# A change to a kernel

A Trainium2 kernel in Tile for eight cores. Each change is traced through the code before it is run; then its result is given, and at the end why.

## The inputs

From the reference program:

~~~python
kernel_name = 'mk_audio_tower_d1_tok_audfeat2048_r4_40c506'
~~~

The reference program's inputs, by name, type and shape, before any split over the cores:

~~~text
x: bfloat16 [64, 4096, 1]
L0_tok_W: bfloat16 [512, 128]
L0_tok_b: bfloat16 [512]
L0_attn_Wq: bfloat16 [3, 512, 512]
L0_attn_Wk: bfloat16 [3, 512, 512]
L0_attn_Wv: bfloat16 [3, 512, 512]
L0_attn_fc_w: bfloat16 [512, 512]
L0_attn_fc_b: bfloat16 [512]
L0_ffn_gate_w: bfloat16 [512, 8]
L0_ffn_w1: bfloat16 [8, 512, 448]
L0_ffn_w2: bfloat16 [8, 448, 512]
L0_ffn_w3: bfloat16 [8, 512, 448]
L0_ffn_sw1: bfloat16 [512, 448]
L0_ffn_sw2: bfloat16 [448, 512]
L0_ffn_sw3: bfloat16 [512, 448]
L0_ffn_expert_bias: bfloat16 [8]
~~~

## The kernel

This version passes the check below.

~~~python
from contextlib import ExitStack
import ml_dtypes
import numpy as np
from concourse import bass, mybir
from concourse.libnrt import get_dma_mask_from_physical
from concourse.libnrt import ArmIdentity
F32 = mybir.dt.float32
BF = mybir.dt.bfloat16
F16 = mybir.dt.float16
AF = mybir.ActivationFunctionType
ALU = mybir.AluOpType
AX = mybir.AxisListType
I32 = mybir.dt.int32
D = 512
NB = 8
NT = 63
T = NB * NT
TP = 2 * NT
NJ = T // TP
PIECES = [
    (0, 0, D // 2), (0, D // 2, D), (1, 0, D), (2, 0, D), (3, D // 2, D), (3, 0, D // 2)
]
H = 3
E = 8
HID = 448
EPS = 1e-5
DENSE = 2
SLOTS = {2: (0, 128, 0, 0), 3: (128, 128, 1, 0), 4: (256, 96, 2, 0), 5: (352, 64, 3, 0), 6: (416, 64, 3, 64)}
NS = 480
ROWS = (128, 128, 96, 128)
def input_shard_spec():
    return {"x": (("core_a", "core_b", "hbm"), None, None)}
def _consts():
    n = 128
    ident = np.eye(n)
    tri = np.triu(np.ones((n, n)), 1)
    ones = np.ones((n, n))
    ca = np.concatenate([ident, tri, ones], axis=1).astype(np.float16)
    iota = np.broadcast_to(np.arange(n)[None, :], (n, n)).astype(np.float16)
    owner = np.zeros((4, n))
    slot = np.zeros((n, 4))
    caps = np.where(np.arange(E) < DENSE, 1e9, 0.0)
    for p, (_, w, g, q) in SLOTS.items():
        owner[g, q : q + w] = p
        slot[q : q + w, g] = np.arange(w)
        caps[p] = w
    rows = np.concatenate([np.repeat(np.arange(DENSE)[:, None], n, 1), owner]).reshape(1, -1)
    rowsel = np.zeros((E, E, n))
    for e in range(E):
        rowsel[e, e, :] = 1
    rowsel = np.concatenate([rowsel.reshape(E, -1), np.repeat(rows, E, 0)], 1).astype(np.float16)
    blk = np.arange(TP) // NT
    per = [np.arange(E, 0, -1), np.arange(E), caps]
    per = [np.broadcast_to(a[None, :], (n, E)) for a in per]
    f32 = np.concatenate([slot, *per], axis=1).astype(np.float32)
    blocks = np.where(blk[:, None] == blk[None, :], 0.0, -1e30)
    bf = ml_dtypes.bfloat16
    return ca, iota, rowsel, f32, blocks.astype(bf)
def _ranks():
    by_rank = {}
    for k in range(512):
        a = ArmIdentity(k, n=512)
        by_rank[a.node_id_4, a.logical] = a.pa
    return by_rank
def kernel(tc, ins, outs):
    nc = tc.nc
    v = nc.vector
    x = ins["x"]
    out = outs[0]
    names = ("ca", "iota", "rowsel", "cf", "blocks")
    cnp = dict(zip(names, _consts()))
    cdr = {k: nc.inline_tensor(a, name=k + "_d") for k, a in cnp.items()}
    groups = [list(range(8))]
    by_rank = _ranks()
    outf = out[:, :, :].rearrange("(r a) n f -> r (a n) f", r=8)
    with (
        tc.sbuf_pool(name="const", bufs=1) as cp,
        tc.sbuf_pool(name="wts", bufs=1) as wp,
        tc.sbuf_pool(name="act", bufs=1) as ap_,
        tc.sbuf_pool(name="sm", bufs=4) as sm,
        tc.psum_pool(name="acc", bufs=1) as pacc,
        tc.psum_pool(name="pw", bufs=4) as pw,
        ExitStack() as es,
    ):
        def psum(shape, dt=F32):
            return pw.tile(shape, dt, name="pw", tag="w")
        dts = {"ca": F16, "iota": F16, "rowsel": F16, "cf": F32}
        cs = {k: cp.tile(list(cnp[k].shape), dts[k], name=k) for k in dts}
        ident = cs["ca"][:, 0:128]
        tri = cs["ca"][:, 128:256]
        ones = cs["ca"][:, 256:384]
        iota = cs["iota"]
        rowsel = cs["rowsel"][:, 0 : E * 128].rearrange("p (e n) -> p e n", e=E)
        owner = cs["rowsel"][:, E * 128 :]
        c32 = cs["cf"]
        identb = cp.tile([128, 128], BF, name="identb")
        onesb = cp.tile([1, 128], BF, name="onesb")
        blocks = cp.tile([128, TP], BF, name="blocks")
        mhalf = cp.tile([128, 1], F32, name="mhalf")
        v.memset(mhalf[:], -0.5)
        gw = cp.tile([128, 4, E], BF, name="gw")
        ebias = cp.tile([128, E], BF, name="ebias")
        acc = [pacc.tile([128, D], F32, name=f"acc{j}") for j in range(NJ)]
        x2 = ap_.tile([TP, NJ, D], F16, name="x2")
        hS = ap_.tile([128, 4, T], BF, name="hS")
        x2T = ap_.tile([128, 4, T], F16, name="x2T")
        def acc_add(j, lhsT, rhs, cols=slice(0, D), to=None, start=False):
            nc.tensor.matmul(
                (acc[j] if to is None else to)[0 : lhsT.shape[-1], cols], lhsT, rhs,
                start=start, stop=True, skip_group_check=True,
            )
        def stats(js, neg):
            n = len(js)
            st = sm.tile([TP, n, 6], F32, name="bst", tag="bst")
            mv = sm.tile([TP, n, 2], F32, name="bmv", tag="bmv")
            rs = sm.tile([TP, n, 1], F32, name="brs", tag="brs")
            for i, j in enumerate(js):
                v.bn_stats(st[:, i, :], acc[j][0:TP, :])
            for i in range(n):
                v.bn_aggr(mv[:, i, :], st[:, i, :])
            v.tensor_scalar(mv[:, :, 1:2], mv[:, :, 1:2], EPS, None, op0=ALU.add)
            half = mhalf[0:TP, :].unsqueeze(1).to_broadcast([TP, n, 1])
            nc.gpsimd.tensor_tensor(rs[:], mv[:, :, 1:2], half, op=ALU.pow)
            res = []
            for i, j in enumerate(js):
                nm = None
                if j in neg:
                    nm = sm.tile([TP, 1], F32, name="bnm", tag="bnm")
                    nc.gpsimd.tensor_scalar(
                        nm[:], mv[:, i, 0:1], rs[:, i, :], -1.0, op0=ALU.mult, op1=ALU.mult
                    )
                res.append((mv[:, i, :], rs[:, i, :], nm))
            return res
        def normalize(dst, j, mv, rs, nm):
            if nm is None:
                v.tensor_scalar(
                    dst[0:TP, j, :], acc[j][0:TP, :], mv[:, 0:1], rs,
                    op0=ALU.subtract, op1=ALU.mult,
                )
            else:
                nc.scalar.activation(
                    dst[0:TP, j, :], acc[j][0:TP, :], AF.Identity, bias=nm[:], scale=rs
                )
        guA = wp.tile([128, E, 4, 2 * HID], BF, name="guA")
        gu_s = wp.tile([128, 4, 2 * HID], BF, name="gu_s")
        dn_s = wp.tile([128, 4, D], BF, name="dn_s")
        def load_expert(gu, dn, w1, w3, w2):
            return [
                nc.sync.dma_start(out=gu[:, :, 0:HID], in_=w1),
                nc.sync.dma_start(out=gu[:, :, HID:512], in_=w3[:, :, 384:448]),
                nc.sync.dma_start(out=gu[:, :, 512:896], in_=w3[:, :, 0:384]),
                nc.sync.dma_start(out=dn[:, 0:3, :], in_=w2[0]),
                nc.sync.dma_start(out=dn[0:64, 3, :], in_=w2[1]),
            ]
        def behind(ins, dmas):
            for d in dmas:
                tc.add_manual_dep(
                    d.ins, ins.ins.name,
                    mybir.DependencyInfo(mybir.DependencyClass.Sync, mybir.DependencyReason.DATA),
                    reason="loads behind the exchanges",
                )
        def expert_src(e):
            if isinstance(e, int) and e < 0:
                w1, w3, w2 = (ins[f"L0_ffn_sw{k}"][:, :].unsqueeze(0) for k in (1, 3, 2))
            else:
                w1, w3, w2 = (ins[f"L0_ffn_w{k}"][bass.ds(e, 1)] for k in (1, 3, 2))
            up = [w.rearrange("o (p c) n -> p (o c) n", c=4) for w in (w1, w3)]
            return (
                *up,
                (
                    w2[:, 0:384, :].rearrange("o (c p) n -> p (o c) n", p=128),
                    w2[:, 384:448, :].rearrange("o p n -> p (o n)"),
                ),
            )
        with tc.sbuf_pool(name="att", bufs=2, side="right") as at:
            bias = at.tile([1, 2, D], BF, name="bias", bufs=1)
            early = ExitStack()
            ea = early.enter_context(tc.sbuf_pool(name="early", bufs=1))
            gm0 = at.tile([128, 8, 1, 2, 128], F16, name="gm0", bufs=1)
            gm = at.tile([128, 8, 2, 2, 128], F16, name="gm", bufs=1)
            gg = at.tile([128, 8, 3, 2, 128], F16, name="gg", bufs=1)
            gm0send = ea.tile([128, 1, 2, 128], F16, name="gm0send", bufs=1)
            gmsend = ea.tile([128, 2, 2, 128], F16, name="gmsend", bufs=1)
            ggsend = ea.tile([128, 3, 2, 128], F16, name="ggsend", bufs=1)
            patchT = ea.tile([128, T + 2], BF, name="patchT", bufs=1)
            tokwT = ea.tile([128, D], BF, name="tokwT", bufs=1)
            xn = ea.tile([TP, NJ, D], F16, name="xn", bufs=1)
            xnT = at.tile([128, 4, T], F16, name="xnT", bufs=1)
            rr = "(p c) e -> p c e"
            with tc.collective(replica_groups=groups, shared_outs=[gm0[:], gm[:], gg[:]], sems=3) as cc:
                xseg = ea.tile([128, NJ, 128], BF, name="xseg", bufs=1)
                tokw = ea.tile([128, 4, 128], BF, name="tokw", bufs=1)
                xa = x[:, :, :]
                v.memset(xseg[96:128, NJ - 1, :], 0)
                nc.sync.dma_start(
                    out=xseg[:, 0:3, :],
                    in_=bass.AP(xa.tensor, 0, [[64, 128], [64 * 128, 3], [1, 128]]),
                )
                nc.scalar.dma_start(
                    out=xseg[0:127, 3, :],
                    in_=bass.AP(xa.tensor, 3 * 64 * 128, [[64, 127], [1, 128]]),
                )
                nc.sync.dma_start(
                    out=tokw[:], in_=ins["L0_tok_W"][:, :].rearrange("(c p) k -> p c k", p=128)
                )
                nc.scalar.dma_start(out=cs["ca"][:], in_=cdr["ca"][:, :])
                nc.scalar.dma_start(out=bias[:, 0, :], in_=ins["L0_tok_b"][:].unsqueeze(0))
                nc.scalar.dma_start(out=bias[:, 1, :], in_=ins["L0_attn_fc_b"][:].unsqueeze(0))
                pid = nc.sync.partition_id()
                pa = nc.sync.snap((pid // 4) * 256)
                pb = nc.sync.snap((pid % 4) * 128)
                wqs = [ea.tile([128, 4, 256], BF, name=f"wqs{h}", bufs=1) for h in range(3)]
                wvs = [ea.tile([128, 4, 256], BF, name=f"wvs{h}", bufs=1) for h in range(3)]
                wks = [ea.tile([128, 4, 128], BF, name=f"wks{h}", bufs=1) for h in range(3)]
                fcs = ea.tile([128, D], BF, name="fcs", bufs=1)
                for h in range(3):
                    nc.sync.dma_start(
                        out=wqs[h][:],
                        in_=ins["L0_attn_Wq"][h].rearrange(rr, c=4)[:, :, bass.ds(pa, 256)],
                    )
                    nc.sync.dma_start(
                        out=wks[h][:],
                        in_=ins["L0_attn_Wk"][h].rearrange(rr, c=4)[:, :, bass.ds(pb, 128)],
                    )
                nc.sync.dma_start(out=fcs[:], in_=ins["L0_attn_fc_w"][bass.ds(pb, 128), :])
                for h in range(3):
                    nc.sync.dma_start(
                        out=wvs[h][:],
                        in_=ins["L0_attn_Wv"][h].rearrange(rr, c=4)[:, :, bass.ds(pa, 256)],
                    )
                idle = ea.tile([128, D], BF, name="idle", bufs=1)
                v.memset(idle[:], 0)
                pidle = psum([128, D])
                def warm(n):
                    nc.tensor.matmul(pidle[:, 0:n], idle[:, 0:128], idle[:, 0:n], start=True, stop=True)
                for i in range(6):
                    warm(D)
                v.memset(patchT[:, T:], 0)
                v.tensor_copy(identb[:], ident)
                v.tensor_copy(onesb[:], ones[0:1, :])
                def part_mm(lw, rw):
                    p = psum([128, 2, 128])
                    for i in range(2):
                        for dc in range(4):
                            nc.tensor.matmul(
                                p[:, i, :], lw[:, dc, i * 128 : (i + 1) * 128], rw[:, dc, :],
                                start=dc == 0, stop=dc == 3,
                            )
                    return p
                def part(dst, lw, rw, scale=1.0):
                    return nc.scalar.mul(dst, part_mm(lw, rw)[:], scale)
                def gather(k, dst, src):
                    return cc.remote_dma_broadcast_einops(
                        dst[:].rearrange("p r a b c -> p r (a b c)"),
                        src[:].rearrange("p a b c -> p (a b c)"),
                        remote_sem=cc.sems[k], repeat="R p f -> S p R f",
                    )
                def token(j):
                    nc.tensor.matmul(
                        acc[j][:], patchT[:, j * TP : j * TP + 128], tokwT[:], start=False, stop=True
                    )
                def token_bias(j):
                    nc.tensor.matmul(acc[j][:], onesb[:], bias[:, 0, :], start=True, stop=False)
                def turn_xn(j):
                    p = psum([128, 4, TP], F16)
                    for c in range(4):
                        nc.tensor.transpose(
                            p[:, c, :], xn[:, j, c * 128 : (c + 1) * 128], ident[0:TP, 0:TP]
                        )
                    (v.tensor_copy if j % 2 else nc.scalar.copy)(
                        xnT[:, :, j * TP : (j + 1) * TP], p[:]
                    )
                ET = mybir.EngineType
                with tc.manual_schedule(engines={ET.PE, ET.DVE, ET.Activation, ET.Pool}):
                    pt = psum([128, NJ, 128], BF)
                    for j in range(NJ):
                        nc.tensor.transpose(pt[:, j, :], xseg[:, j, :], identb[:])
                    v.tensor_copy(
                        patchT[:, 0:T].rearrange("p (b n) -> p b n", n=NT),
                        pt[:].rearrange("p j (b n) -> p (j b) n", n=64)[:, :, 0:NT],
                    )
                    warm(192)
                    pt2 = psum([128, 4, 128], BF)
                    for c in range(4):
                        nc.tensor.transpose(pt2[:, c, :], tokw[:, c, :], identb[:])
                    nc.scalar.copy(tokwT[:], pt2[:].rearrange("p c f -> p (c f)"))
                    warm(192)
                    for j in range(NJ):
                        token_bias(j)
                        token(j)
                    sent = part(gm0send[:, 0], wqs[0], wks[0])
                    behind(sent, [
                        nc.sync.dma_start(out=blocks[0:TP, :], in_=cdr["blocks"][:, :]),
                    ])
                    st = stats([0, 1], [0])
                    inc0 = gather(0, gm0, gm0send)
                    st += stats([2, 3], [2])
                    normalize(xn, 0, *st[0])
                    normalize(xn, 1, *st[1])
                    part(gmsend[:, 0], wqs[1], wks[1])
                    p2 = part_mm(wqs[2], wks[2])
                    turn_xn(0)
                    turn_xn(1)
                    fcT = ea.tile([128, 4, 128], BF, name="fcT", bufs=1)
                    p = psum([128, 4, 128], BF)
                    for dc in range(4):
                        nc.tensor.transpose(p[:, dc, :], fcs[:, dc::4], identb[:])
                    nc.scalar.copy(fcT[:], p[:])
                    normalize(xn, 2, *st[2])
                    normalize(xn, 3, *st[3])
                    nc.scalar.copy(gmsend[:, 1], p2[:])
                    inc1 = gather(1, gm, gmsend)
                    for j in range(2):
                        acc_add(j, onesb[:, 0:TP], bias[:, 1, :])
                    part(ggsend[:, 0], wvs[0], fcT, 1.0 / H)
                    turn_xn(3)
                    turn_xn(2)
                    for j in range(2, NJ):
                        acc_add(j, onesb[:, 0:TP], bias[:, 1, :])
                    part(ggsend[:, 1], wvs[1], fcT, 1.0 / H)
                    sent = part(ggsend[:, 2], wvs[2], fcT, 1.0 / H)
                    inc2 = gather(2, gg, ggsend)
                scale = 1.0 / float(np.sqrt(np.float32(D)))
                def Mw(h, ec, c):
                    g, i = (gm, h - 1) if h else (gm0, 0)
                    return g[:, (ec // 2) * 4 + c, i, ec % 2, :]
                def Gw(h, ec):
                    a = (ec // 2) * 4
                    return gg[:, a : a + 4, h, ec % 2, :]
                def scores(h):
                    QT = at.tile([128, 4, T], F16, name="QT")
                    for c in range(4):
                        p = psum([128, T])
                        for ec in range(4):
                            nc.tensor.matmul(
                                p[:], Mw(h, ec, c), xnT[:, ec, :], start=ec == 0, stop=ec == 3
                            )
                        v.tensor_scalar(QT[:, c, :], p[:], scale, None, op0=ALU.mult)
                    s = psum([TP, NJ, TP])
                    for j in range(NJ):
                        js = slice(j * TP, (j + 1) * TP)
                        for ec in range(4):
                            nc.tensor.matmul(
                                s[:, j, :], xnT[:, ec, js], QT[:, ec, js],
                                start=ec == 0, stop=ec == 3,
                            )
                    sp = s
                    s = at.tile([TP, NJ, TP], F32, name="sm")
                    v.tensor_tensor(
                        s[:], sp[:], blocks[0:TP, :].unsqueeze(1).to_broadcast([TP, NJ, TP]),
                        op=ALU.add,
                    )
                    nmx = sm.tile([TP, NJ], F32, name="nmx", tag="nmx")
                    den = sm.tile([TP, NJ], F32, name="den", tag="den")
                    v.tensor_reduce(nmx[:], s[:], axis=AX.X, op=ALU.max, negate=True)
                    w = at.tile([TP, NJ, TP], F16, name="w")
                    for j in range(NJ):
                        nc.scalar.activation(
                            w[:, j, :], s[:, j, :], AF.Exp, bias=nmx[:, j : j + 1],
                            accum_out=den[:, j : j + 1],
                        )
                    rec = sm.tile([TP, NJ], F32, name="rec", tag="rec")
                    v.reciprocal(rec[:], den[:])
                    return w, rec
                def values(heads, done=None, before=None, after=None):
                    V = {h: at.tile([TP, NJ, D], F16, name="V") for h, _ in heads}
                    steps = [(j, h, wr) for j in range(NJ) for h, wr in heads]
                    def add(i):
                        j, h, (w, _) = steps[i]
                        acc_add(j, w[:, j, :], V[h][:, j, :])
                        if done and h == heads[-1][0]:
                            done(j)
                    for i, (j, h, (_, rec)) in enumerate(steps):
                        if before:
                            before(i)
                        p = psum([TP, D])
                        for ec in range(4):
                            nc.tensor.matmul(
                                p[:].rearrange("p (a b) -> p a b", a=4),
                                xnT[:, ec, j * TP : (j + 1) * TP], Gw(h, ec),
                                start=ec == 0, stop=ec == 3,
                            )
                        nc.scalar.mul(V[h][:, j, :], p[:], rec[:, j : j + 1])
                        if i:
                            add(i - 1)
                        if after:
                            after(i)
                    add(len(steps) - 1)
                cc.wait_inc(cc.sems[0], inc0, acquire=[gm0[:]])
                wr0 = scores(0)
                cc.wait_inc(cc.sems[1], inc1, acquire=[gm[:]])
                wr1 = scores(1)
                cc.wait_inc(cc.sems[2], inc2, acquire=[gg[:]])
            behind(sent, [
                nc.sync.dma_start(out=cs[nm][:], in_=cdr[nm][:, :]) for nm in ("iota", "rowsel", "cf")
            ])
            behind(sent, [
                nc.sync.dma_start(
                    out=gw[:], in_=ins["L0_ffn_gate_w"][:, :].rearrange("(p c) e -> p c e", c=4)
                ),
                nc.sync.dma_start(
                    out=ebias[:], in_=ins["L0_ffn_expert_bias"][:].partition_broadcast(128)
                ),
            ])
            early.close()
            wd = es.enter_context(tc.sbuf_pool(name="wts2", bufs=1, reuse_waits="tile"))
            dnA = wd.tile([128, E, 4, D], BF, name="dnA")
            behind(sent, load_expert(gu_s, dn_s, *expert_src(-1)))
            for e in range(E):
                behind(sent, load_expert(guA[:, e], dnA[:, e], *expert_src(e)))
            values([(0, wr0)])
            wr2 = scores(2)
            def turn(j):
                p = psum([128, 4, TP], F16)
                for c in range(4):
                    nc.tensor.transpose(p[:, c, :], x2[:, j, c::4], ident[0:TP, 0:TP])
                return (v.tensor_copy if j == 3 else nc.scalar.copy)(
                    x2T[:, :, j * TP : (j + 1) * TP], p[:]
                )
            lgs = []
            def gate(j):
                if not lgs:
                    bank = psum([128, 2, 2 * TP])
                    lgs.append(bank[0:TP, 1, 0 : NJ * E].rearrange("p (j e) -> p j e", j=NJ))
                    lgs.append(bank[:, 0, :])
                lg = lgs[0]
                for c in range(4):
                    nc.tensor.matmul(
                        lg[:, j, :], x2T[:, c, j * TP : (j + 1) * TP], gw[:, c, :],
                        start=c == 0, stop=c == 3,
                    )
            order = es.enter_context(ExitStack())
            def fix_order(i):
                if i == 4:
                    order.enter_context(
                        tc.manual_schedule(engines={ET.PE, ET.DVE, ET.Activation, ET.Pool})
                    )
            last = []
            def done(j):
                st = stats([j], ())[0]
                if j < NJ - 1:
                    normalize(x2, j, *st)
                else:
                    last.append(st)
            values(
                [(1, wr1), (2, wr2)], done, fix_order, lambda i: (i in (6, 7) and turn(i - 6), i == 7 and gate(0))
            )
        with (
            tc.sbuf_pool(name="ffn", bufs=2, side="right", reuse_waits="tile") as fp,
        ):
            def hidden(i, gu, xin, dst, lo=0, hi=T, exp_table=False, later=None, between=None, bank=None):
                w = hi - lo
                two = psum([128, 2, w]) if 2 * w <= 512 and i < 3 else None
                def chunk(m):
                    if bank is not None:
                        p = bank
                    else:
                        p = psum([128, w]) if two is None else two[:, m // 4, :]
                    for c in range(4):
                        nc.tensor.matmul(
                            p[:, 0:w], gu(c, m), xin[:, c, lo:hi], start=c == 0, stop=c == 3
                        )
                    return p
                n = 64 if i == 3 else 128
                g = chunk(i)
                if between:
                    between()
                u = g[64:128, :] if i == 3 else chunk(4 + i)[:, 0:w]
                if exp_table:
                    th = fp.tile([128, hi - lo], F32, name="th", tag="th", bufs=3)
                    gg = fp.tile([128, T], BF, name="sg", tag="sg", bufs=3)[:, 0 : hi - lo]
                    act = lambda: nc.scalar.activation(th[0:n, :], g[0:n, :], AF.Tanh, scale=0.5)
                    if later is None:
                        act()
                    else:
                        later.append(act)
                    steps = [
                        lambda: v.scalar_tensor_tensor(
                            gg[0:n, :], th[0:n, :], 1.0, g[0:n, :], op0=ALU.add, op1=ALU.mult
                        ),
                        lambda: v.scalar_tensor_tensor(
                            dst[0:n, i, lo:hi], gg[0:n, :], 0.5, u, op0=ALU.mult, op1=ALU.mult
                        ),
                    ]
                    if later is None:
                        for f in steps:
                            f()
                    else:
                        later.extend(steps)
                    return
                sg = fp.tile([128, T], BF, name="sg", tag="sg", bufs=3)
                nc.scalar.activation(sg[0:n, lo:hi], g[0:n, :], AF.Silu)
                if later is None:
                    v.tensor_tensor(dst[0:n, i, lo:hi], u, sg[0:n, lo:hi], op=ALU.mult)
                else:
                    later.append(
                        lambda: v.tensor_tensor(
                            dst[0:n, i, lo:hi], u, sg[0:n, lo:hi], op=ALU.mult
                        )
                    )
            def rows_down(j, h, dn, cols=slice(0, D), to=None, ks=range(4)):
                for k in ks:
                    n = 64 if k == 3 else 128
                    acc_add(
                        j, h[0:n, k, j * TP : (j + 1) * TP], dn(n, k, cols), cols, to,
                        to is not None and k == 0,
                    )
            def shared_hidden(i, lo, hi, **how):
                hidden(i, lambda c, m: gu_s[:, c, m * 128 : (m + 1) * 128], x2T, hS, lo, hi, **how)
            def shared_down(j, ks=range(4)):
                rows_down(j, hS, lambda n, k, cols: dn_s[0:n, k, cols], ks=ks)
            R = [TP, NJ, E]
            def rt(nm, shape=R, dt=F32):
                return sm.tile(shape, dt, name=nm, tag=nm, bufs=1)
            desc8 = c32[0:TP, 4 : 4 + E]
            eidx = c32[0:TP, 12 : 12 + E]
            caps = c32[0:TP, 20 : 20 + E]
            def first_half(i, **how):
                shared_hidden(i, 0, 2 * TP, exp_table=True, **how)
            first_half(0)
            normalize(x2, NJ - 1, *last[0])
            turn(2)
            gate(1)
            first_half(1)
            post3, post2, post0 = [], [], []
            first_half(3, later=post3, bank=lgs[1])
            gate(2)
            first_half(2, later=post2, between=lambda: turn(3))
            gate(3)
            shared_hidden(0, 2 * TP, T, exp_table=True, later=post0)
            lg = lgs[0]
            def bc(a):
                return a.unsqueeze(2).to_broadcast(R)
            nmx, den, rec = (rt(n, [TP, NJ]) for n in ("rmx", "rden", "rrec"))
            ex, sc, tt, top = (rt(n) for n in ("ex", "sc", "tt", "top"))
            v.tensor_reduce(nmx[:], lg[:], axis=AX.X, op=ALU.max, negate=True)
            for j in range(NJ):
                nc.scalar.activation(
                    ex[:, j, :], lg[:, j, :], AF.Exp, bias=nmx[:, j : j + 1],
                    accum_out=den[:, j : j + 1],
                )
            post = post3 + post2 + post0
            for i in (0, 3, 6):
                post[i]()
            v.reciprocal(rec[:], den[:])
            post[1]()
            v.tensor_tensor(sc[:], ex[:], bc(rec[:]), op=ALU.mult)
            post[2]()
            v.tensor_tensor(tt[:], sc[:], ebias[0:TP].unsqueeze(1).to_broadcast(R), op=ALU.add)
            post[4]()
            ix = rt("ix", R, mybir.dt.uint32)
            ixf = rt("ixf", [TP, NJ, 2])
            for j in range(NJ):
                v.max(out=top[:, j, :], in_=tt[:, j, :])
            for j in range(NJ):
                v.max_index(out=ix[:, j, :], in_max=top[:, j, :], in_values=tt[:, j, :])
            post[5]()
            v.tensor_copy(ixf[:], ix[:, :, 0:2])
            post[7]()
            sels = [rt(f"s{k}") for k in range(2)]
            for k in range(2):
                v.tensor_tensor(
                    sels[k][:], eidx.unsqueeze(1).to_broadcast(R), bc(ixf[:, :, k]), op=ALU.is_equal
                )
            selb = rt("selb", R, F16)
            v.tensor_tensor(selb[:], sels[0][:], sels[1][:], op=ALU.add)
            scm16 = rt("scm16", R, F16)
            v.tensor_tensor(scm16[:], sc[:], selb[:], op=ALU.mult)
            post[8]()
            scm = rt("scm")
            nc.gpsimd.tensor_tensor(scm[:], sc[:], selb[:], op=ALU.mult)
            shared_hidden(1, 2 * TP, T)
            shared_down(0, (0, 1))
            shared_down(1, (0, 1))
            late_mult = []
            shared_hidden(2, 2 * TP, T, later=late_mult)
            shared_down(0, (3, 2))
            ct = psum([TP, E])
            for j in range(NJ):
                nc.tensor.matmul(
                    ct[:], ones[0:TP, 0:TP], selb[:, j, :], start=j == 0, stop=j == NJ - 1
                )
            RS = [TP, E, E]
            key = rt("key", [TP, E])
            gt = rt("gt", RS)
            pos = rt("pos", [TP, E])
            oh = rt("oh", RS)
            v.scalar_tensor_tensor(key[:], ct[:], 8.0, desc8, op0=ALU.mult, op1=ALU.add)
            v.tensor_tensor(
                gt[:], key[:].unsqueeze(1).to_broadcast(RS), key[:].unsqueeze(2).to_broadcast(RS),
                op=ALU.is_gt,
            )
            v.tensor_reduce(pos[:], gt[:], axis=AX.X, op=ALU.add)
            cts = rt("cts", [TP, 1, E])
            v.tensor_copy(cts[:, 0, :], ct[:])
            posd = rt("posd", [E, E])
            posc = rt("posc", [E, 1])
            v.scalar_tensor_tensor(
                posd[:], pos[0:E, :], 1.0, ident[0:E, 0:E], op0=ALU.mult, op1=ALU.mult,
                accum_out=posc[:],
            )
            own = rt("own", [E, (DENSE + 4) * 128], F16)
            def owners(lo, hi):
                lo, hi = lo * 128, hi * 128
                v.tensor_scalar(own[:, lo:hi], owner[:, lo:hi], posc[:], None, op0=ALU.is_equal)
            owners(0, DENSE)
            def rank_rows(src):
                prT = psum([E, NJ, TP], F16)
                for j in range(NJ):
                    nc.tensor.transpose(prT[:, j, :], src[:, j, :], ident[0:TP, 0:TP])
                rT = fp.tile([E, T], F16, name="rT", tag="rT")
                nc.scalar.copy(rT[:], prT[:].rearrange("e j n -> e (j n)"))
                return rT
            def row(k, rT, sel=None):
                p = psum([128, T])
                lhsT = own[:, k * 128 : (k + 1) * 128] if sel is None else sel
                nc.tensor.matmul(p[:], lhsT, rT[:], start=True, stop=True)
                return p
            shared_down(1, (3, 2))
            scT = rank_rows(scm16)
            shared_hidden(3, 2 * TP, T, later=late_mult)
            v.tensor_tensor(
                oh[:], pos[:].unsqueeze(1).to_broadcast(RS), eidx.unsqueeze(2).to_broadcast(RS),
                op=ALU.is_equal,
            )
            def by_size(nm, src, n, eng):
                tmp = rt(nm + "t", [TP, n, E, E])
                o = rt(nm, [TP, n, E])
                for a in range(n):
                    eng.tensor_tensor(
                        tmp[:, a], src[:, a, :].unsqueeze(1).to_broadcast(RS), oh[:], op=ALU.mult
                    )
                def finish():
                    v.tensor_reduce(o[:], tmp[:], axis=AX.X, op=ALU.add)
                    return o
                return finish() if eng is v else finish
            idxp = by_size("idxp", eidx.unsqueeze(1), 1, v)
            idxi = rt("idxi", [1, E], I32)
            v.tensor_copy(idxi[:], idxp[0:1, 0, :])
            for f in late_mult:
                f()
            class Dense:
                def __init__(self, p, srow, tag="hD", bufs=2):
                    self.p = p
                    sb = fp.tile([128, T], F16, name="sb", tag="sb")
                    nc.scalar.copy(sb[:], srow[:])
                    self.xs = fp.tile([128, 4, T], F16, name="xs", tag="xs")
                    for c in range(4):
                        v.tensor_tensor(self.xs[:, c, :], x2T[:, c, :], sb[:], op=ALU.mult)
                    self.h = fp.tile([128, 4, T], BF, name=tag, tag=tag, bufs=bufs)
                def expert(self):
                    p = self.p
                    at = bass.ds(p, 1) if isinstance(p, int) else p
                    self.e = nc.tensor.value_load(idxi[0:1, at], min_val=0, max_val=E - 1)
                    return self
                def hidden(self, i):
                    def gu(c, m):
                        w = guA[:, bass.ds(self.e, 1), c, m * 128 : (m + 1) * 128]
                        return w.rearrange("p o n -> p (o n)")
                    hidden(i, gu, self.xs, self.h)
                def down(self, j, cols=slice(0, D), to=None):
                    def dn(n, k, cols):
                        return dnA[0:n, bass.ds(self.e, 1), k, cols].rearrange("p o n -> p (o n)")
                    rows_down(j, self.h, dn, cols, to)
            d0 = Dense(0, row(0, scT))
            r1 = row(1, scT)
            shared_down(2)
            rk = psum([TP, NJ, E])
            nc.tensor.matmul(
                rk[:].rearrange("p j e -> p (j e)"), tri[0:TP, 0:TP],
                selb[:].rearrange("p j e -> p (j e)"), start=True, stop=False,
            )
            for j in range(NJ - 1):
                n = NJ - 1 - j
                nc.tensor.matmul(
                    rk[:, j + 1 :, :], ones[0:TP, 0:TP],
                    selb[:, j, :].unsqueeze(1).to_broadcast([TP, n, E]),
                    start=False, stop=(j == NJ - 2),
                )
            rm = rt("rm")
            rm16 = rt("rm16", R, F16)
            v.scalar_tensor_tensor(rm[:], rk[:], 1.0, selb[:], op0=ALU.add, op1=ALU.mult)
            v.tensor_scalar(rm[:], rm[:], -1.0, None, op0=ALU.add)
            v.tensor_copy(rm16[:], rm[:])
            shared_down(3)
            d0.expert()
            wx = [
                (fp.tile([128, 4, 2 * HID], BF, name=f"gu{i}", bufs=1),
                 fp.tile([128, 4, D], BF, name=f"dn{i}", bufs=1))
                for i in range(3)
            ] + [(gu_s, dn_s)]
            own_w = {}
            def reload(i):
                p = list(SLOTS)[i]
                e = nc.sync.value_load(idxi[0:1, p : p + 1], min_val=0, max_val=E - 1)
                own_w[p] = wx[i]
                load_expert(*own_w[p], *expert_src(e))
            for i in range(4):
                reload(i)
            scB = by_size("scB", scm, NJ, nc.gpsimd)
            rmB = by_size("rmB", rm, NJ, nc.gpsimd)
            d0.hidden(0)
            d1 = Dense(1, r1)
            owners(DENSE, DENSE + 4)
            rT = rank_rows(rm16)
            d0.hidden(1)
            scB, rmB = scB(), rmB()
            d0.hidden(2)
            PT = []
            def combiner(g):
                r = fp.tile([128, T], F16, name="sb", tag="sb")
                nc.scalar.copy(r[:], row(DENSE + g, rT)[:])
                PT.append(fp.tile([128, T], BF, name=f"PT{g}", tag=f"PT{g}", bufs=1))
                v.tensor_scalar(PT[g][:], r[:], c32[:, g : g + 1], None, op0=ALU.is_equal)
            PA = fp.tile([TP, NJ, NS], F16, name="PA", bufs=1)
            def dispatcher(j, eng):
                for p, (s0, w, _, _) in SLOTS.items():
                    eng.tensor_scalar(
                        PA[:, j, s0 : s0 + w], iota[0:TP, 0:w], rmB[:, j, p : p + 1],
                        scB[:, j, p : p + 1], op0=ALU.is_equal, op1=ALU.mult,
                    )
            dispatcher(2, nc.gpsimd)
            dispatcher(3, nc.gpsimd)
            d0.hidden(3)
            dispatcher(0, v)
            d1.expert()
            d1.hidden(0)
            combiner(0)
            dispatcher(1, v)
            d1.hidden(1)
            combiner(1)
            cp_ = by_size("cp", cts, 1, v)
            over = rt("over", [1, E])
            overm = rt("overm", [1, 1])
            overi = rt("overi", [1, E + 3], I32)
            overp = rt("overp", [1, 2, E])
            overl = rt("overl", [1, 2])
            v.tensor_tensor(over[:], cp_[0:1, 0, :], caps[0:1], op=ALU.subtract)
            v.tensor_reduce(overm[:], over[:], axis=AX.X, op=ALU.max)
            v.tensor_scalar(overi[:, E : E + 1], overm[:], 0.0, None, op0=ALU.is_gt)
            v.tensor_scalar(over[:], over[:], 0.0, None, op0=ALU.is_gt)
            v.tensor_tensor(overp[:, 0, :], over[:], desc8[0:1], op=ALU.mult)
            v.scalar_tensor_tensor(
                overp[:, 1, :], eidx[0:1], 1.0, over[:], op0=ALU.add, op1=ALU.mult
            )
            v.tensor_reduce(overl[:], overp[:], axis=AX.X, op=ALU.max)
            v.tensor_scalar(
                overi[:, E + 1 : E + 2], overl[:, 0:1], -1.0, float(E), op0=ALU.mult, op1=ALU.add
            )
            v.tensor_copy(overi[:, E + 2 : E + 3], overl[:, 1:2])
            d1.hidden(2)
            combiner(2)
            d1.hidden(3)
            combiner(3)
            d0.down(0)
            d0.down(1)
            order.close()
            anyover = nc.values_load(overi[0:1, E : E + 1], min_val=0, max_val=1)
            with tc.If(anyover > 0):
                caps4 = caps.unsqueeze(1).to_broadcast(R)
                late = rt("late")
                late16 = rt("late16", R, F16)
                v.tensor_tensor(late[:], rmB[:], caps4, op=ALU.is_ge)
                v.tensor_tensor(late16[:], late[:], scB[:], op=ALU.mult)
                lT = rank_rows(late16)
                lo, hi = (
                    nc.values_load(overi[0:1, E + k : E + k + 1], min_val=0, max_val=E - 2 + k)
                    for k in (1, 2)
                )
                with tc.For_i(lo, hi) as p:
                    p = nc.s_assert_within(
                        p, DENSE, E - 1, skip_runtime_bounds_check_because="lo <= p < hi <= E"
                    )
                    sel = rowsel[0:E, bass.ds(p, 1), :].rearrange("e o n -> e (o n)")
                    d = Dense(bass.ds(p, 1), row(0, lT, sel), "hO", 1).expert()
                    for i in range(4):
                        d.hidden(i)
                    for j in range(NJ):
                        d.down(j)
            flat = guA[:].rearrange("p e c n -> p (e c n)")
            ob = flat[0:TP, 0 : NJ * D].rearrange("p (j f) -> p j f", j=NJ)
            used = NJ * D
            recv = []
            for _, lo, hi in PIECES:
                n = 7 * (hi - lo)
                recv.append(flat[:, used : used + n].rearrange("p (r f) -> p r f", r=7))
                used += n
            for i in range(len(SLOTS) - len(wx)):
                gu = flat[:, used : used + 8 * HID].rearrange("p (c n) -> p c n", c=4)
                dn = flat[:, used + 8 * HID : used + 8 * HID + 4 * D]
                wx.append((gu, dn.rearrange("p (c n) -> p c n", c=4)))
                used += 8 * HID + 4 * D
                reload(len(wx) - 1)
            xgA = fp.tile([128, 4, NS], F16, name="xgA", bufs=1)
            for c in range(4):
                p = psum([128, NS])
                for j in range(NJ):
                    nc.tensor.matmul(
                        p[:], x2[:, j, c::4], PA[:, j, :], start=j == 0, stop=j == NJ - 1
                    )
                (nc.scalar.copy if c % 2 else v.tensor_copy)(xgA[:, c, :], p[:])
            YA = {}
            def slots_hidden(p):
                s0, w, _, _ = SLOTS[p]
                gu = own_w[p][0]
                if w > 64:
                    G = [psum([128, 4, w]), psum([128, 3, w])]
                else:
                    both = psum([128, 7, w])
                    G = [both[:, 0:4, :], both[:, 4:7, :]]
                for m in range(7):
                    for c in range(4):
                        nc.tensor.matmul(
                            G[m // 4][:, m % 4, :], gu[:, c, m * 128 : (m + 1) * 128],
                            xgA[:, c, s0 : s0 + w], start=c == 0, stop=c == 3,
                        )
                sg = fp.tile([128, 4, w], BF, name="sgA", tag="sgA")
                nc.scalar.activation(sg[:], G[0][:], AF.Silu)
                h = fp.tile([128, 4, w], BF, name="hA", tag="hA")
                v.tensor_tensor(h[:, 0:3, :], G[1][:], sg[:, 0:3, :], op=ALU.mult)
                v.tensor_tensor(h[0:64, 3, :], G[0][64:128, 3, :], sg[0:64, 3, :], op=ALU.mult)
                return h
            def slots_down(p, h):
                _, w, g, q = SLOTS[p]
                if q == 0:
                    YA[g] = fp.tile([128, D], BF, name="YA", tag="YA", bufs=4)
                y = psum([128, D])
                for k in range(4):
                    n = 64 if k == 3 else 128
                    nc.tensor.matmul(
                        y[q : q + w, :], h[0:n, k, :], own_w[p][1][0:n, k, :],
                        start=k == 0, stop=k == 3,
                    )
                nc.scalar.copy(YA[g][q : q + w, :], y[q : q + w, :])
            def combine(j, cols=slice(0, D), to=None):
                for g, n in enumerate(ROWS):
                    acc_add(j, PT[g][0:n, j * TP : (j + 1) * TP], YA[g][0:n, cols], cols, to)
            with tc.collective(replica_groups=groups, shared_outs=recv, sems=len(PIECES)) as cc:
                prev = None
                for p in SLOTS:
                    h = slots_hidden(p)
                    if prev:
                        slots_down(*prev)
                    prev = p, h
                slots_down(*prev)
                for i, (j, lo, hi) in enumerate(PIECES):
                    eng = nc.scalar.copy if i % 2 else v.tensor_copy
                    dst = ob[:, j, lo:hi]
                    cols = slice(lo, hi)
                    if j == NJ - 1 and lo:
                        d0.down(j)
                        w = hi - lo
                        part0 = [fp.tile([128, 2 * TP], F32, name="th", tag="th", bufs=3) for _ in range(2)]
                        halves = [slice(lo, lo + w // 2), slice(lo + w // 2, hi)]
                        for t, c in zip(part0, halves):
                            nc.scalar.copy(t[0:TP, 0 : w // 2], acc[j][0:TP, c])
                        right = psum([128, D])
                        d1.down(j, cols, right)
                        combine(j, cols, right)
                        for t, c in zip(part0, halves):
                            v.tensor_tensor(
                                ob[:, j, c], right[0:TP, c], t[0:TP, 0 : w // 2], op=ALU.add
                            )
                        continue
                    if j == NJ - 1:
                        d1.down(j, cols)
                        combine(j, cols)
                    elif lo == 0:
                        if j > 1:
                            d0.down(j)
                        d1.down(j)
                        combine(j)
                    eng(dst, acc[j][0:TP, cols])
                for arm in tc.SwitchCoreId([mybir.EngineType.Pool, mybir.EngineType.SP], n=512):
                    me = arm.logical % 8
                    rank = [by_rank[arm.node_id_4, arm.logical - me + r] for r in range(8)]
                    masks = [get_dma_mask_from_physical(r.phys, rank[0].phys) for r in rank]
                    if me:
                        for i, (j, lo, hi) in enumerate(PIECES):
                            cc.remote_dma(
                                recv[i][0:TP, me - 1, :], ob[:, j, lo:hi], remote_sem=cc.sems[i],
                                pid=rank[0].pnc, routing_id=rank[0].rid, dma_engine_mask=masks[me],
                            )
                        continue
                    cc.wait_entry_barrier(synchronizes=recv)
                    for i, (j, lo, hi) in enumerate(PIECES):
                        js = slice(j * TP, (j + 1) * TP)
                        cc.wait_inc(
                            cc.sems[i], sum(m.bit_count() for m in masks[1:]),
                            acquire=[recv[i]],
                        )
                        nc.sync.dma_start(out=outf[0, js, lo:hi], in_=ob[:, j, lo:hi])
                        nc.sync.dma_start(
                            out=outf[1:8, js, lo:hi].rearrange("r p f -> p r f"),
                            in_=recv[i][0:TP],
                        )
~~~

## The check

Each version is built for the chip and then run in the instruction-level simulator with its race detector on. The run must end, and the outputs must be finite and agree with the reference within bounds. A version can fail by a data race, a semaphore race, a deadlock, NaN or inf, wrong values, a read of memory that it has not written, or a refusal by the build. The simulator fills memory that was never written with NaN and refuses most reads of bytes that still belong to an earlier tile. Tile gives a tile its slot at its first write; tiles of one tag take their slots in the order in which the code first writes them, while other ready work may be reordered; a deadlock over slots is found when the kernel is built.

## Change 1, to the kernel above

~~~diff
--- before.py
+++ after.py
@@ -362,7 +362,7 @@
                     rec = sm.tile([TP, NJ], F32, name="rec", tag="rec")
                     v.reciprocal(rec[:], den[:])
                     return w, rec
-                def values(heads, done=None, before=None, after=None):
+                def values(heads, done=None, before=None, mid=None, after=None):
                     V = {h: at.tile([TP, NJ, D], F16, name="V") for h, _ in heads}
                     steps = [(j, h, wr) for j in range(NJ) for h, wr in heads]
                     def add(i):
@@ -375,6 +375,8 @@
                             before(i)
                         p = psum([TP, D])
                         for ec in range(4):
+                            if ec == 2 and mid:
+                                mid(i)
                             nc.tensor.matmul(
                                 p[:].rearrange("p (a b) -> p a b", a=4),
                                 xnT[:, ec, j * TP : (j + 1) * TP], Gw(h, ec),
@@ -443,12 +445,15 @@
                 else:
                     last.append(st)
             values(
-                [(1, wr1), (2, wr2)], done, fix_order, lambda i: (i in (6, 7) and turn(i - 6), i == 7 and gate(0))
+                [(1, wr1), (2, wr2)], done, fix_order,
+                mid=lambda i: i == 7 and turn(0),
+                after=lambda i: i == 7 and (turn(1), gate(0)),
             )
         with (
             tc.sbuf_pool(name="ffn", bufs=2, side="right", reuse_waits="tile") as fp,
         ):
-            def hidden(i, gu, xin, dst, lo=0, hi=T, exp_table=False, later=None, between=None, bank=None):
+            def hidden(i, gu, xin, dst, lo=0, hi=T, exp_table=False, later=None, between=None, bank=None,
+                       at=None):
                 w = hi - lo
                 two = psum([128, 2, w]) if 2 * w <= 512 and i < 3 else None
                 def chunk(m):
@@ -490,7 +495,9 @@
                     return
                 sg = fp.tile([128, T], BF, name="sg", tag="sg", bufs=3)
                 nc.scalar.activation(sg[0:n, lo:hi], g[0:n, :], AF.Silu)
-                if later is None:
+                if at is not None:
+                    v.tensor_tensor(dst[at : at + n, lo:hi], u, sg[0:n, lo:hi], op=ALU.mult)
+                elif later is None:
                     v.tensor_tensor(dst[0:n, i, lo:hi], u, sg[0:n, lo:hi], op=ALU.mult)
                 else:
                     later.append(
@@ -639,15 +646,22 @@
             v.tensor_copy(idxi[:], idxp[0:1, 0, :])
             for f in late_mult:
                 f()
+            dn2 = fp.tile([128, D], BF, name="dnp", bufs=1)
+            h2 = fp.tile([128, T], BF, name="hpair", bufs=1)
+            for p in range(DENSE):
+                e = nc.sync.value_load(idxi[0:1, p : p + 1], min_val=0, max_val=E - 1)
+                nc.sync.dma_start(out=dn2[p * 64 : p * 64 + 64, :], in_=expert_src(e)[2][1])
             class Dense:
                 def __init__(self, p, srow, tag="hD", bufs=2):
                     self.p = p
+                    self.pair = isinstance(p, int)
                     sb = fp.tile([128, T], F16, name="sb", tag="sb")
                     nc.scalar.copy(sb[:], srow[:])
                     self.xs = fp.tile([128, 4, T], F16, name="xs", tag="xs")
                     for c in range(4):
                         v.tensor_tensor(self.xs[:, c, :], x2T[:, c, :], sb[:], op=ALU.mult)
-                    self.h = fp.tile([128, 4, T], BF, name=tag, tag=tag, bufs=bufs)
+                    n = 3 if self.pair else 4
+                    self.h = fp.tile([128, n, T], BF, name=tag, tag=tag, bufs=bufs)
                 def expert(self):
                     p = self.p
                     at = bass.ds(p, 1) if isinstance(p, int) else p
@@ -657,11 +671,16 @@
                     def gu(c, m):
                         w = guA[:, bass.ds(self.e, 1), c, m * 128 : (m + 1) * 128]
                         return w.rearrange("p o n -> p (o n)")
-                    hidden(i, gu, self.xs, self.h)
+                    if i == 3 and self.pair:
+                        hidden(i, gu, self.xs, h2, at=self.p * 64)
+                    else:
+                        hidden(i, gu, self.xs, self.h)
                 def down(self, j, cols=slice(0, D), to=None):
                     def dn(n, k, cols):
                         return dnA[0:n, bass.ds(self.e, 1), k, cols].rearrange("p o n -> p (o n)")
-                    rows_down(j, self.h, dn, cols, to)
+                    rows_down(j, self.h, dn, cols, to, range(3) if self.pair else range(4))
+                    if self.pair and self.p:
+                        acc_add(j, h2[:, j * TP : (j + 1) * TP], dn2[:, cols], cols, to)
             d0 = Dense(0, row(0, scT))
             r1 = row(1, scT)
             shared_down(2)
~~~

### Trace

1. The diff, hunk by hunk.
- `values` gains `mid`, called before the `ec == 2` matmul into `p` (PSUM tag "w", 4 slots).
- The second `values` call moves `turn(0)` from step 6 into the middle of step 7; `turn(1)` and `gate(0)` stay after step 7.
- `hidden` gains `at`: a direct product into `dst[at : at + n, lo:hi]`.
- New tiles `dn2` [128, 512] BF and `h2` [128, 504] BF, one slot each in `ffn`, with two SP loads indexed by `idxi`.
- `Dense` gains `pair`; paired experts keep 3 chunks in "hD", send chunk 3 to `h2`, and multiply `h2` with `dn2` once, in `d1.down`.

2. Arguments. `done, fix_order` are positional and still land on `done` and `before`; `mid` and `after` are named. The first call, `values([(0, wr0)])`, leaves all of them None. In `hidden`, `at` is a local parameter; `Dense.expert` assigns its own `at`. The new loop rebinds `p` and `e`, but the later helpers take or assign their own. Nothing is captured wrongly.

3. Is x2 written before the moved transposes? There are 8 steps, (0,1), (0,2), ..., (3,2). Step i runs `add(i - 1)`, and `done(j)` follows head 2. `done(0)` therefore runs in step 2 and `done(1)` in step 4. `turn(0)` and `turn(1)`, both in step 7, come after both normalizations. `gate(0)` reads x2T columns 0:126, written by the copy of `turn(0)`, issued earlier.

4. Can the "w" slots deadlock with `p` open? At step 7 the last tiles are p4, p5, p6, p7. The tile of `turn(0)` takes the slot of p4, whose reader `nc.scalar.mul(V[h][:, j, :], p[:], ...)` was issued in step 4. `turn(1)` takes p5's and the gate bank p6's. On ACT the order is V(6), copy of turn(0), V(7), copy of turn(1). The copy of turn(0) needs only the transposes, which PE issues after two matmuls of p7; V(7) needs the other two matmuls, next on PE. No engine waits on something behind itself.

5. Do the transposes inside an open group damage it? By the Trainium skill on PSUM, a narrow transpose clears the written bits of its own bank, and clearing is confined to that bank and the quadrants written. `turn(0)` has its own "w" tile, padded to one bank, so p7's bits stay set and ec 2 and 3 accumulate. The `start=ec == 0` and `stop=ec == 3` flags are unchanged.

6. New SP loads. `idxi` is written by `v.tensor_copy(idxi[:], idxp[0:1, 0, :])` before the loop, and the value_load depends on it. `expert_src(e)[2][1]` is `w2[:, 384:448, :]` as [64, 512]; the destination `dn2[0:64, :]`, then `dn2[64:128, :]`, is [64, 512] BF, as `load_expert` already moves from this view. Each half lies on dim 0. SP is outside the manual schedule; these loads wait for idxi and for freed attention bytes, neither of which needs a Dense product.

7. The product with `at`. For i = 3, chunk m = 3 holds columns 384:512 of gu: 64 of w1, then 64 of w3. `u = g[64:128, :]` is in PSUM, `sg[0:64]` in SBUF. For d1 the output is `h2[64:128, 0:504]`. There is one PSUM input and one SBUF input, so neither the one-PSUM-input rule nor the vector page's hang condition, which needs two SBUF tensor inputs in different quadrants, is met. Starts 0 and 64 fit 64 partitions. `later` is None and `exp_table` False for Dense, so this branch is reached.

8. Who writes h2 and dn2 before the first read? d0.hidden(3) writes h2 0:64, d1.hidden(3) writes 64:128, and the DMAs write both halves of dn2. The first read is `d1.down(0)` in PIECES, after `order.close()` and the If. All 128 partitions and 504 columns are covered. Row r < 64 pairs d0's tail with the rank-0 expert's rows 384:448; row 64 + r pairs d1's tail with the rank-1 expert's. The sum is what two k = 3 passes gave.

9. Is each tail added exactly once?
- j = 0, 1: d0.down earlier with k 0..2, then d1.down with k 0..2 and the pair.
- j = 2: d0.down, d1.down once, columns 0:512.
- j = 3, piece (3, 256, 512): `d0.down(j)` covers all columns without the tail and is copied to `part0`; `d1.down(j, cols, right)` starts `right` at k = 0 and adds k 1, 2 and the pair with start False; combine follows, then `part0` is added.
- j = 3, piece (3, 0, 256): `d1.down(j, cols)` adds the pair to acc columns 0:256.
Each column gets each tail once. The pair's lhsT is [128, 126], its rhs [128, 256] or [128, 512], one bank.

10. The overflow loop. `Dense(bass.ds(p, 1), ..., "hO", 1)` is not an int, so `pair` is False, n = 4, and chunk 3 goes to its own h and dnA. `self.pair and self.p` short-circuits. For d0, `self.p` is 0, so it adds no pair; d1 does.

11. Space, per partition, padded to 32 bytes. const 5632, wts 68608, act 12160, sm 8032, dnA 32768: 127200. ffn before: th 3072, sg 3072, rT 2048, sb 2048, xs 8064, hD 8064, gu 21504, dn 12288, PT 4096, PA 3840, hO 4032, xgA 3840, sgA 2048, hA 2048, YA 4096: 84160. Total 211360. Two hD tiles go from 4032 to 3040, saving 1984; dn2 and h2 add 1024 each. The new total is 211424 against about 212,800, so about 1,400 bytes remain.

12. Slot order. hD still has two slots for two tiles; "dnp" and "hpair" are single tiles with one slot each. The bytes of the closed attention pool reach them under `reuse_waits="tile"`, as for `gu0`.

13. Weighing. The riskiest new access is the 128-row read of `h2` with `dn2`; it is closed by `hidden(i, gu, self.xs, h2, at=self.p * 64)` for both experts and the two DMA halves, all before d1.down. The interleaved transposes are closed by their separate bank. No fault remains in the printed lines; the narrow space margin leaves a small doubt. The forecast is a pass.

Verdict before the run: it passes the check (chance of passing: 87 in 100).

### Result

The version passed the check.

## Why change 1 passed

A near version deadlocked:

~~~text
concourse.bass_interp.DeadlockException: Deadlock detected!
Tile dn2_972 (needed by I-1013, InstDMACopy from kernel.py::152) is waiting for a slot of tag 'dn2' (without tag= or offset=, a tile's tag is its name) of pool 'ffn' (bufs=1); all of that tag's slots are held by dn2_906.
If the tiles on a line above must be live at the same time, raise bufs= for their tag or give some of them another tag.
Core 0, ins I-1014, InstDMACopy from kernel.py::153 deadlocked waiting for instruction I-1013, InstDMACopy from kernel.py::152 to start in instruction I-1014
[cut]
~~~

From that version to this one:

~~~diff
--- before.py
+++ after.py
@@ -647,6 +647,6 @@
             for f in late_mult:
                 f()
-            dn2 = fp.tile([128, D], BF, name="dn2", bufs=1)
-            h2 = fp.tile([128, T], BF, name="h2", bufs=1)
+            dn2 = fp.tile([128, D], BF, name="dnp", bufs=1)
+            h2 = fp.tile([128, T], BF, name="hpair", bufs=1)
             for p in range(DENSE):
                 e = nc.sync.value_load(idxi[0:1, p : p + 1], min_val=0, max_val=E - 1)
@@ -661,5 +661,6 @@
                     for c in range(4):
                         v.tensor_tensor(self.xs[:, c, :], x2T[:, c, :], sb[:], op=ALU.mult)
-                    self.h = fp.tile([128, 4, T], BF, name=tag, tag=tag, bufs=bufs)
+                    n = 3 if self.pair else 4
+                    self.h = fp.tile([128, n, T], BF, name=tag, tag=tag, bufs=bufs)
                 def expert(self):
                     p = self.p
~~~

The easiest break lies in the name of the new tile. A tile without tag= or offset= takes its name as its tag, as the message states. Pool `ffn` later creates the reload tiles with `name=f"dn{i}", bufs=1` for i = 0 to 2, so "dn2" is taken. This version writes `name="dnp"`, which no other tile of the pool uses, and "hpair" is equally free.

In the near version the pair tile was also named "dn2". The message shows dn2_972 waiting for that tag's single slot, held by dn2_906. Only the pair tile and the third reload tile carry that tag, and line 152 is the `dn[:, 0:3, :]` load of `load_expert`. So dn2_906 is the pair tile and dn2_972 the tile that `reload(2)` loads. The pair is last read by `d1.down` in the PIECES loop. In the code's order the `slots_down` calls come before that, and one of them needs the reloaded weights. Reordering does not help: the `right` tile of `d1.down(j, cols, right)` has the PSUM tag "w", as has the `y` tile of that `slots_down`, and tiles of one tag are first written in the code's order. So the slot could not be freed in time.

The line `n = 3 if self.pair else 4` matters too. With separate names and two four-chunk hD tiles the sum would be 213408 bytes against about 212,800 (not run). With three chunks it is 211424. The near version's shared tag hid that growth, since it held 212384.

On a chip. No chip run of this version is shown, and a pass in the simulator leaves that open.

The trace in hindsight. The forecast was right. Step 12 decided the tag question: dnp and hpair have one tile and one slot each. It did not compare them with `name=f"dn{i}"`, the comparison that the near version shows to matter. Step 11 decided the space: the recount gives 127200 + 84160 = 211360, then 211424, leaving about 1,400 bytes. The pass settles the narrow space margin for the build, and in the simulator the interleaved transposes of step 5 and the 128-row read of step 8. No step rested on left-out lines.

To carry over. When a change adds a tile without tag= or offset= to a Tile pool, compare its name with every name the pool generates, f-string names included: a shared name with bufs=1 makes two long-lived tiles compete for one slot. Then recount the pool's bytes with the names separate.
